# A change to a kernel

A Trainium2 kernel in raw Bass. Each change is traced through the code before it is run; then its result is given, and at the end why.

## The kernel

This version passes the check below. Parts that the changes do not touch are left out, as marked.

~~~python
from contextlib import ExitStack
import concourse.bass as bass
import numpy as np
from concourse import mybir
def adaln_block(nc, x_d, wq_d, bq_d, wk_d, bk_d, wv_d, bv_d, wo_d, bo_d,
                w1_d, b1_d, w2_d, b2_d, gw_d, gb_d, temp_d, c_d, wmod_d, out_d):
    F32, BF16, U32, F32R = mybir.dt.float32, mybir.dt.bfloat16, mybir.dt.uint32, mybir.dt.float32r
    ALU, ACT, AX = mybir.AluOpType, mybir.ActivationFunctionType, mybir.AxisListType
    ds = bass.ds
    P = 128
    B, S, D = x_d.shape
    E, _, F = w1_d.shape
    H, DK = 16, D // 16
    MOD = 6
    G = 512
    GT = G // P
    KG = S // G
    NG = B * KG
    QT = S // P
    FC = F // P
    SLOTS = 8
    ITERS = B * H // SLOTS
    AHEAD = 2
    QUAD = 4
    NPART = 3
    PAIRS = 6
    ROWS = PAIRS * DK
    SHIFT = 2 * ROWS
    NT = B * QT
    KROWS = SHIFT + NPART
    HW = 16
    OUTS = B * H // 2
    RING = 4
    PV, MISC = 6, 7
    W_LOADS = 13
    SCALE = 1.0 / float(np.sqrt(DK))
    EPS = 1e-5
    ctx = ExitStack()
    with ctx:
        def sb(name, shape, dt=F32):
            return ctx.enter_context(nc.sbuf_tensor(name, shape, dt))
        def sem(name):
            return ctx.enter_context(nc.semaphore(name))
        x_sb = sb("x_sb", [P, NG, GT, D])
# ... lines 45 to 47 left out
        ident = sb("ident", [P, P])
# ... lines 49 to 53 left out
        wo_ga = sb("wo_ga", [P, B, D])
# ... lines 55 to 73 left out
        o_st = qf
        oT = kf
# ... lines 76 to 78 left out
        def placed_in(stack):
            return lambda name, shape, dt=F32: stack.enter_context(nc.sbuf_tensor(name, shape, dt))
        with ExitStack() as attention_phase:
            sa = placed_in(attention_phase)
            o_all = sa("o_all", [P, OUTS, GT, KG, 2 * DK])
            v_all = sa("v_all", [P, B * H * QT * DK])
            q_stack = sa("q_stack", [P, SLOTS, S], BF16)
            k_stack = sa("k_stack", [P, SLOTS // 2, S], BF16)
# ... lines 87 to 131 left out
        psum = ctx.enter_context(nc.psum_tensor("psum", [P, 8 * 512], F32))
        def bank(n, k=1):
            return psum[:, n * 512:(n + k) * 512]
        q_dram = nc.dram_tensor("q_dram", (B * H, DK, NPART, S), BF16, kind="Internal").ap()
        k_dram = nc.dram_tensor("k_dram", (B * H, DK, NPART, S), BF16, kind="Internal").ap()
# ... lines 137 to 142 left out
        stats_done, var_ready, rstd_ready, xn_ready, xT_ready, hT_ready = (
            sem(n) for n in ("stats_done", "var_ready", "rstd_ready", "xn_ready", "xT_ready", "hT_ready"))
# ... lines 145 to 151 left out
        st_ready, exp_done, mx_ready, mx_free, k_chain, nmax_split, nmaxT_ready, nmaxT_evac = (
            sem(n) for n in ("st_ready", "exp_done", "mx_ready", "mx_free", "k_chain", "nmax_split", "nmaxT_ready", "nmaxT_evac"))
        pv_done, pv_evac, oT_ready, rsum_ready, o_done, v_staged = (
            sem(n) for n in ("pv_done", "pv_evac", "oT_ready", "rsum_ready", "o_done", "v_staged"))
        o_staged, xg_ready, ao_ready, ao_evac, y_mm, x2_ready = (
            sem(n) for n in ("o_staged", "xg_ready", "ao_ready", "ao_evac", "y_mm", "x2_ready"))
# ... lines 158 to 169 left out
        def wait_apart(eng, semaphore, value):
            eng.wait_ge(semaphore, value)
            eng.sem_inc(waits_apart, 1)
# ... lines 173 to 176 left out
        def _(sp):
# ... lines 178 to 197 left out
            def store_parts(g):
                b, k = g // KG, g % KG
                for split, parts, dram, written in ((q_split, q_parts, q_dram, q_written),
                                                    (k_split, k_parts, k_dram, k_written)):
                    sp.wait_ge(split, 2 + g + 1)
                    rows = dram[b * H:(b + 1) * H, :, :, k * G:(k + 1) * G]
                    sp.dma_start(rows.rearrange("h d n t -> (h d) n t"), parts[:, k, :, :]).then_inc(written[k], 16)
            STACK = [(0, 3, 0), (3, 2, 1), (5, 1, 2)]
            def load_q(i, s):
                r = (s % 2) * ROWS
                for at, n, _ in STACK:
                    src = q_dram[ds(i * SLOTS + s, 1), :, 0:n, :].rearrange("a d n t -> (a d) n t")
                    sp.dma_start(q_stack[r + at * DK:r + (at + n) * DK, s, :], src).then_inc(q_loaded[s], 16)
            def load_k(i, s):
                r = (s % 2) * ROWS
                for at, n, part in STACK:
                    src = k_dram[ds(i * SLOTS + s, 1), :, part:part + 1, :].rearrange("a d n t -> (a d) n t")
                    sp.dma_start(k_stack[r + at * DK:r + (at + n) * DK, s // 2, :],
                                 src.broadcast_to([DK, n, S])).then_inc(k_loaded[s // 2], 16)
            for g in range(NG):
                store_parts(g)
# ... lines 219 to 232 left out
            def store_shift(m_count, s):
                sp.wait_ge(nmaxT_evac, 1 + m_count)
                sp.dma_start(q_stack[SHIFT:KROWS, s, :], nmaxT[:, s, :]).then_inc(shift_loaded[s], 16)
            for s in range(AHEAD - 1):
                store_shift(s + 1, s)
            def attention(i, first=False, last=False):
                for s in range(SLOTS):
                    if s == 0:
                        for n, src in enumerate((w1_d[ds(i, 1), :, :].rearrange("e d f -> (e d) f"),
                                                 w2_d[ds(i, 1), :, :].rearrange("e (c f) d -> (e f) c d", f=P))):
                            dst = w12_raw[:, n, :]
                            sp.wait_ge(w_split, i + 1)
                            sp.dma_start(dst if n == 0 else dst.rearrange("p (c d) -> p c d", c=FC), src)\
                              .then_inc(w12_loaded, 16)
                    if not last or s <= SLOTS - AHEAD:
                        store_shift(SLOTS * i + s + AHEAD, (s + AHEAD - 1) % SLOTS)
                    if not last:
                        sp.wait_ge(st_ready, SLOTS * 16 * i + 16 * (s + 1))
                        load_q(i + 1, s)
                        if s % 2:
                            load_k(i + 1, s - 1)
                            load_k(i + 1, s)
            attention(0, first=True)
            with sp.Fori(1, ITERS - 1) as i:
                attention(i)
            attention(ITERS - 1, last=True)
            with sp.Fori(0, NG) as g:
                sp.wait_ge(out_ready, 1 + g + 1)
                sp.dma_start(out_v[ds(g, 1), :, :, :].rearrange("g p t d -> (g p) (t d)"),
# ... lines 262 to 264 left out
        def _(pool):
# ... lines 266 to 269 left out
            def link(ins):
                chain[0] += 1
                ins.then_inc(pool_chain, 1)
                pool.wait_ge(pool_chain, chain[0])
# ... lines 274 to 280 left out
            for c in range(2):
                link(nc.gpsimd.affine_select(out=to_rows[:, :, :], in_=to_rows[:, :, :], compare_op=ALU.not_equal,
                                             fill=1.0, base=-2 * 32 * c, pattern=[[-32, 2], [-1, 2 * HW]],
                                             channel_multiplier=1))
            nc.gpsimd.memset(mhalf[:, :], -0.5).then_inc(consts_made, 1)
            pool.wait_ge(consts_made, 1)
            for n, (part, value) in enumerate(((q_stack[:, :, :], 0.0), (k_stack[SHIFT:P, :, :], 1.0),
# ... lines 288 to 294 left out
            def rstd_of(count):
                pool.wait_ge(var_ready, count)
                link(nc.gpsimd.tensor_scalar(vareps[:, :], var[:, 3, :], EPS, None, ALU.add))
                for part in (slice(0, KG * GT), slice(KG * GT, NT)):
                    nc.gpsimd.tensor_tensor(rstd[:, part], vareps[:, part], mhalf[:, part],
                                            ALU.pow).then_inc(rstd_ready, 1)
            rstd_of(1)
            with pool.Fori(0, B) as b:
                for k in range(KG):
# ... lines 304 to 308 left out
                    wait_apart(pool, k_chain, g * 2 + 1)
                    nc.gpsimd.tensor_copy(part[1], kf[:, k, :]).then_inc(k_chain, 1)
                    pool.wait_ge(k_chain, g * 2 + 2)
                    nc.gpsimd.tensor_tensor(part[2], kf[:, k, :], part[1], ALU.subtract).then_inc(k_split, 1)
            def stage_v(i, quad, pv_count):
                wait_apart(pool, pv_done, pv_count)
                W = QUAD * QT * DK
                v_v = v_all[:, ds(i * 2 * W + quad * W, W)].rearrange("p (s a k d) -> p a s k d", a=2, k=QT, d=DK)
                for a in range(2):
                    ins = nc.gpsimd.tensor_copy(v_stage[:, quad * QUAD + a:(quad + 1) * QUAD:2, :, a * HW:a * HW + DK],
                                                v_v[:, a, :, :, :])
                ins.then_inc(v_staged, 1)
            def split_max(m, s):
                wait_apart(pool, mx_free, 2 + QT * (m + 1))
                r1, r2 = nmax_r[:, s, 0, :], nmax_r[:, s, 1, :]
                part = [nmax_p[:, s, n, :] for n in range(NPART)]
                nc.gpsimd.tensor_copy(part[0], nmax[:, s, :]).then_inc(sm_chain, 1)
                wait_apart(pool, sm_chain, 4 * m + 1)
                nc.gpsimd.tensor_tensor(r1, nmax[:, s, :], part[0], ALU.subtract).then_inc(sm_chain, 1)
                wait_apart(pool, sm_chain, 4 * m + 2)
                nc.gpsimd.tensor_copy(part[1], r1).then_inc(sm_chain, 1)
                wait_apart(pool, sm_chain, 4 * m + 3)
                nc.gpsimd.tensor_tensor(r2, r1, part[1], ALU.subtract).then_inc(sm_chain, 1)
                wait_apart(pool, sm_chain, 4 * m + 4)
                nc.gpsimd.tensor_copy(part[2], r2).then_inc(nmax_split, 1)
            pool.wait_ge(v_evac, 2 + NG)
            stage_v(0, 0, RING)
            for m in range(AHEAD):
                split_max(m, m)
            def attention(i, first=False, last=False):
                for s in range(SLOTS):
                    if s == 0:
                        stage_v(i, 1, RING + QT * SLOTS * i)
                    if not last or s < SLOTS - AHEAD:
                        split_max(SLOTS * i + s + AHEAD, (s + AHEAD) % SLOTS)
                    if s == 2:
                        for t in range(GT):
                            xt = x_sb[:, ds(i, 1), t, :].rearrange("p a d -> p (a d)")
                            ins = nc.gpsimd.tensor_tensor(
                                xt, xt, gaboB[:, ds(i // KG, 1), :].rearrange("p a d -> p (a d)"), ALU.add)
                        ins.then_inc(xg_ready, 1)
                    if s == 5:
                        pool.wait_ge(w12_loaded, 32 * (i + 1))
                        for n, w in enumerate((w1, w2)):
                            high, low = (w[:, j, ds(i, 1), :].rearrange("p a f -> p (a f)") for j in range(2))
                            nc.gpsimd.tensor_copy(high, w12_raw[:, n, :]).then_inc(ws_chain, 1)
                            pool.wait_ge(ws_chain, 2 * i + n + 1)
                            ins = nc.gpsimd.tensor_tensor(low, w12_raw[:, n, :], high.bitcast(F32), ALU.subtract)
                        ins.then_inc(w_split, 1)
                    if s == QUAD and not last:
                        stage_v(i + 1, 0, RING + QT * (SLOTS * i + QUAD))
            attention(0, first=True)
            with pool.Fori(1, ITERS - 1) as i:
                attention(i)
            attention(ITERS - 1, last=True)
            HALF_OUTS = H // 2
            pool.wait_ge(o_done, 1 + OUTS)
            with pool.Fori(0, B) as b:
                for k in range(KG):
                    g = b * KG + k
                    wait_apart(pool, ao_ready, (b + 1) * KG)
                    for t in range(GT):
                        last = nc.gpsimd.tensor_copy(
                            o_st[:, k, t * D:(t + 1) * D].rearrange("p (a e) -> p a e", a=HALF_OUTS),
                            o_all[:, ds(b * HALF_OUTS, HALF_OUTS), t, k, :])
                    last.then_inc(o_staged, 1)
            rstd_of(2)
            with pool.Fori(0, B) as b:
                for k in range(KG):
                    g = b * KG + k
                    pool.wait_ge(h2_ready, 2 + g + 1)
                    one = [h2[:, j, ds(g * G, G)] for j in range(2)]
                    nc.gpsimd.tensor_tensor(one[1], hT[:, k, :], one[0].bitcast(F32), ALU.subtract).then_inc(h2_low, 1)
            link(nc.gpsimd.memset(sel[:, :, :], 0.0))
            for n in range(NPART):
                link(nc.gpsimd.affine_select(out=sel[:, :, :], in_=sel[:, :, :], compare_op=ALU.not_equal, fill=1.0,
                                             base=-n * E, pattern=[[-1, E], [0, P]], channel_multiplier=1))
            nc.gpsimd.memset(wT_parts[:, :], 0.0).then_inc(sel_ready, 1)
            with pool.Fori(0, NG) as g:
                for e in range(E):
# ... lines 389 to 394 left out
        def _(act):
# ... lines 396 to 414 left out
            def modulate(g, k, b):
                wait_apart(act, xT_ready, 2 + g + 1)
                nc.scalar.activation(hT[:, k, :], bank(k), ACT.Identity,
                                     bias=mod_c[:, 0, ds(b, 1)], scale=mod_c[:, 1, ds(b, 1)]).then_inc(hT_ready, 1)
            def project(g, k, b):
                for mm_done, split, written, full, parts, src, bias, evac in (
                        (q_mm, q_split, q_written, qf, q_parts, 2, bq, q_evac),
                        (k_mm, k_split, k_written, kf, k_parts, 4, bk, k_evac)):
                    act.wait_ge(mm_done, g + 1)
                    act.wait_ge(split, g + 1)
                    nc.scalar.activation(full[:, k, :], bank(src + k), ACT.Identity, bias=bias[:, :])
                    act.wait_ge(written[k], (b + 1) * 16)
                    nc.scalar.activation(parts[:, k, 0, :], bank(src + k), ACT.Identity,
                                         bias=bias[:, :]).then_inc(evac, 1)
# ... lines 429 to 437 left out
            def evac_shift(m, s):
                act.wait_ge(nmaxT_ready, m + 1)
                nc.scalar.activation(nmaxT[:, s, :], bank(MISC)[0:NPART * QT, 0:P // 2].bitcast(BF16),
                                     ACT.Copy).then_inc(nmaxT_evac, 1)
            def evac_pv(n, s):
                act.wait_ge(pv_done, RING + QT * n)
                nc.scalar.activation(pv_sb[:, s // 2 % 2, :], bank(PV), ACT.Copy).then_inc(pv_evac, 1)
            for m in range(AHEAD - 1):
                evac_shift(m, m)
            def attention(i, first=False, last=False):
                for s in range(SLOTS):
                    n = SLOTS * i + s
                    for kt in range(QT):
                        act.wait_ge(pv_done, QT * n + kt + 1)
                        for half in range(2):
                            if kt == 1 and half == 1 and s % 2 == 0 and not (first and s == 0):
                                evac_pv(n, (s - 2) % SLOTS)
                            if kt == 3 and half == 1 and (not last or s <= SLOTS - AHEAD):
                                evac_shift(n + AHEAD - 1, (s + AHEAD - 1) % SLOTS)
                            act.wait_ge(st_ready, 16 * n + 2 * kt + half + 1)
                            nc.scalar.activation(probs[:, kt % RING, half * 512:(half + 1) * 512], bank(half),
                                                 ACT.Exp, scale=SCALE).then_inc(exp_done, 1)
                if last:
                    evac_pv(SLOTS * i + SLOTS, SLOTS - 2)
            attention(0, first=True)
            with act.Fori(1, ITERS - 1) as i:
                attention(i)
            attention(ITERS - 1, last=True)
            with act.Fori(0, B) as b:
                for k in range(KG):
                    g = b * KG + k
                    act.wait_ge(ao_ready, KG + g + 1)
                    nc.scalar.activation(oT[:, k, :], bank(k), ACT.Copy).then_inc(ao_evac, 1)
            with act.Fori(0, B) as b:
                for k in range(KG):
                    g = b * KG + k
# ... lines 474 to 477 left out
                    nc.scalar.activation(h2[:, 0, ds(g * G, G)], bank(4 + k), ACT.Identity,
                                         bias=mod_c[:, 3, ds(b, 1)], scale=mod_c[:, 4, ds(b, 1)]).then_inc(h2_ready, 1)
            def hidden(g, e):
                unit = g * E + e
# ... lines 482 to 493 left out
            def weights_out(g, e):
                unit = g * E + e
                act.wait_ge(wb_mm, unit + 1)
                act.wait_ge(y2_evac, unit + 1)
                nc.scalar.activation(w_bc[:, e % 2, :], bank(6), ACT.Copy).then_inc(wb_evac, 1)
            def experts(g):
                for e in range(E):
                    hidden(g, e)
                    weights_out(g, e)
                    if e == 1:
                        gate(g - 1)
            def gate(g):
                wait_apart(act, y2_evac, 2 + (g + 1) * E)
                nc.scalar.activation(acc_gb[:, :], acc[:, :], ACT.Copy,
                                     scale=gb_c[:, 0, ds(g // KG, 1)]).then_inc(gated, 1)
# ... lines 509 to 526 left out
        def _(dve):
# ... lines 528 to 538 left out
            def link(ins):
                chain[0] += 1
                ins.then_inc(dve_chain, 1)
                dve.wait_ge(dve_chain, chain[0])
# ... lines 543 to 566 left out
                    link(nc.vector.scalar_tensor_tensor(dst, t0, -1.0, t1, ALU.add, ALU.mult))
            def rows(g, t):
                return x_sb[:, ds(g, 1), t, :].rearrange("p a d -> p (a d)")
            def row_stats(g):
                for t in range(GT):
                    ins = nc.vector.bn_stats(stats[:, ds(g * GT + t, 1), :].rearrange("p a n -> p (a n)"), rows(g, t))
                return ins
            def row_moments():
                m0, v0, m1, v1 = (stats[:, :, n] for n in (1, 2, 4, 5))
                link(nc.vector.tensor_tensor(mean[:, :], m0, m1, ALU.add))
                link(nc.vector.tensor_tensor(var[:, 0, :], m0, m1, ALU.subtract))
                link(nc.vector.tensor_tensor(var[:, 1, :], v0, v1, ALU.add))
                link(nc.vector.tensor_tensor(var[:, 2, :], var[:, 0, :], var[:, 0, :], ALU.mult))
                link(nc.vector.tensor_scalar(var[:, 0, :], var[:, 2, :], 0.25, None, ALU.mult))
                nc.vector.scalar_tensor_tensor(var[:, 3, :], var[:, 1, :], 1.0 / D, var[:, 0, :],
                                               ALU.mult, ALU.add).then_inc(var_ready, 1)
                link(nc.vector.tensor_scalar(mean[:, :], mean[:, :], 0.5, None, ALU.mult))
            def normalise_rows(g, k, done, transposed):
                dve.wait_ge(transposed, g + 1)
                for t in range(GT):
                    one = [a[:, ds(g * GT + t, 1)] for a in (mean, rstd)]
                    ins = nc.vector.tensor_scalar(xn[:, k, t, :], rows(g, t), one[0], one[1], ALU.subtract, ALU.mult)
                ins.then_inc(done, 1)
            silu_and_gates()
            for half in range(2):
                dve.wait_ge(x_loaded[half], 16)
                with dve.Fori(half * B // 2, (half + 1) * B // 2) as b:
                    for k in range(KG):
                        ins = row_stats(b * KG + k)
                    ins.then_inc(stats_done, KG)
            dve.wait_ge(stats_done, NG)
            row_moments()
            dve.wait_ge(w_loaded, W_LOADS * 16)
# ... lines 600 to 605 left out
            HQ = H * QT * DK
# ... lines 607 to 623 left out
            def qkv_rows(g, k):
                normalise_rows(g, k, xn_ready, xT_ready)
# ... lines 626 to 634 left out
            def reduce_max(m, s, qt):
                dve.wait_ge(mx_ready, QT * m + qt + 1)
                nc.vector.tensor_reduce(nmax[:, s, qt:qt + 1], bank(2 + 2 * (qt % 2), 2), AX.X, ALU.max,
                                        negate=True).then_inc(mx_free, 1)
            def row_sums(m, s):
                dve.wait_ge(oT_ready, m + 1)
                o_ps = bank(MISC)[:, 0:GT * 4 * HW].rearrange("p (x e) -> p x e", e=HW)
                nc.vector.reciprocal(rsum[:, s // 2 % 2, :], o_ps[:, :, DK]).then_inc(rsum_ready, 1)
            def normalise(m, s):
                dve.wait_ge(rsum_ready, m + 1)
                o_ps = bank(MISC)[:, 0:GT * 4 * HW].rearrange("p (x e) -> p x e", e=HW)
                nc.vector.tensor_tensor(
                    o_all[:, ds(m, 1), :, :, :].rearrange("p o t k (a d) -> p (o t k a) d", a=2),
                    o_ps[:, :, 0:DK],
                    rsum[:, s // 2 % 2, :].rearrange("p (x a) -> p x a", a=1).broadcast_to([P, 4 * GT, DK]),
                    ALU.mult).then_inc(o_done, 1)
            for m in range(AHEAD):
                for qt in range(QT):
                    reduce_max(m, m, qt)
            def attention(i, first=False, last=False):
                for s in range(SLOTS):
                    for kt in range(QT):
                        if not last or s < SLOTS - AHEAD:
                            reduce_max(SLOTS * i + s + AHEAD, (s + AHEAD) % SLOTS, kt)
                        if s % 2 == 0 and not (first and s == 0):
                            m = SLOTS // 2 * i + s // 2 - 1
                            if kt == 4:
                                row_sums(m, (s - 2) % SLOTS)
                            if kt == 5:
                                normalise(m, (s - 2) % SLOTS)
                if last:
                    row_sums(OUTS - 1, SLOTS - 2)
                    normalise(OUTS - 1, SLOTS - 2)
            attention(0, first=True)
            with dve.Fori(1, ITERS - 1) as i:
                attention(i)
            attention(ITERS - 1, last=True)
            with dve.Fori(0, B) as b:
                for k in range(KG):
                    g = b * KG + k
                    dve.wait_ge(y_mm, g + 1)
                    dve.wait_ge(xg_ready, g + 1)
                    xg = x_sb[:, ds(g, 1), :, :].rearrange("p a t d -> p (a t d)")
                    nc.vector.tensor_tensor(xg, bank(2 + k), xg, ALU.add).then_inc(x2_ready, 1)
                    wait_apart(dve, x2_ready, 2 + g + 1)
                    row_stats(g).then_inc(stats_done, 1)
            dve.wait_ge(stats_done, 2 * NG)
            row_moments()
            dve.wait_ge(rstd_ready, 3)
            def h2_rows(g, k):
                normalise_rows(g, k, xn2_ready, x2T_ready)
            def router(g, k):
                dve.wait_ge(g_mm, g + 1)
                nc.vector.tensor_tensor(logits[:, ds(g * GT, GT), :],
                                        bank(6 + k)[:, 0:GT * E].rearrange("p (t e) -> p t e", e=E),
                                        gbiasB[:, :].rearrange("p (a e) -> p a e", a=1).broadcast_to([P, GT, E]),
                                        ALU.add).then_inc(g_evac, 1)
            h2_rows(0, 0)
            h2_rows(1, 1)
# ... lines 694 to 712 left out
            def low_part(g, e):
                dve.wait_ge(gelu_done, 4 + (g * E + e + 1) * FC)
                u = (e % 2) * FC + FC - 1
                nc.vector.tensor_tensor(hid_hl[:, 1, u, :], hid[:, FC - 1, :], hid_hl[:, 0, u, :].bitcast(F32),
                                        ALU.subtract).then_inc(low_dve, 1)
# ... lines 718 to 723 left out
            def each(a):
                return a.rearrange("p (t a) -> p t a", a=1).broadcast_to([P, NT, E])
# ... lines 726 to 755 left out
            def finish(g):
                dve.wait_ge(outT_mm, g + 1)
                dve.wait_ge(out_stored, (g + 1) * 16)
                nc.vector.tensor_tensor(out_sb[:, :, :].rearrange("p t d -> p (t d)"), bank(7),
                                        x_sb[:, ds(g, 1), :, :].rearrange("p a t d -> p (a t d)"),
                                        ALU.add).then_inc(out_ready, 1)
            def experts(g, start=0):
                for e in range(start, E):
                    if e == 2 and start:
                        combine(0, 0)
                    combine(g if e else g - 1, (e - 1) % E)
                    low_part(g, e)
                    if e == 3 and not start:
                        finish(g - 1)
# ... lines 770 to 776 left out
        def _(pe):
# ... lines 778 to 797 left out
            def transpose_rows(g, k, base, ready, read, done):
                pe.wait_ge(ready, g + 1)
                pe.wait_ge(read, g + 1)
                for t in range(GT):
                    ins = nc.tensor.transpose(bank(base + k)[:, t * P:(t + 1) * P], xn[:, k, t, :], ident[:, :])
                ins.then_inc(done, 1)
            def qkv(g, k):
                pe.wait_ge(hT_ready, 2 + g + 1)
                pe.wait_ge(q_evac, g + 1)
                mm(bank(2 + k), wT[:, 0, :], hT[:, k, :], start=True, stop=True).then_inc(q_mm, 1)
                pe.wait_ge(k_evac, g + 1)
                mm(bank(4 + k), wT[:, 1, :], hT[:, k, :], start=True, stop=True).then_inc(k_mm, 1)
                pe.wait_ge(v_evac, g + 1)
                for t in range(GT):
                    ins = mm(bank(6 + k)[:, t * D:(t + 1) * D], hT[:, k, t * P:(t + 1) * P], wT[:, 2, :],
                             start=True, stop=True)
                ins.then_inc(v_mm, 1)
            def x_rows(g, k):
                transpose_rows(g, k, 0, xn_ready, hT_ready, xT_ready)
# ... lines 817 to 828 left out
            def scores_for_max(i, s, m, qt, halves=(0, 1)):
                if qt == 0 and 0 in halves:
                    pe.wait_ge(q_loaded[s], 3 * 16 * (i + 1))
                    pe.wait_ge(k_loaded[s // 2], 2 * 3 * 16 * (i + 1))
                if 0 in halves:
                    pe.wait_ge(mx_free, QT * m + qt + 1)
                for half in halves:
                    last = mm(bank(2 + 2 * (qt % 2) + half), q_stack[0:SHIFT, s, qt * P:(qt + 1) * P],
                              k_stack[0:SHIFT, s // 2, half * 512:(half + 1) * 512], start=True, stop=True)
                if 1 in halves:
                    last.then_inc(mx_ready, 1)
            def scores(i, s, kt, half):
                n = SLOTS * i + s
                if kt == 0 and half == 0:
                    pe.wait_ge(shift_loaded[s], 16 * (i + 1))
                pe.wait_ge(exp_done, 16 * n + 2 * kt + half + 1)
                mm(bank(half), k_stack[0:KROWS, s // 2, kt * P:(kt + 1) * P],
                   q_stack[0:KROWS, s, half * 512:(half + 1) * 512], start=True, stop=True).then_inc(st_ready, 1)
            def transpose_shift(m, s, o_count):
                pe.wait_ge(nmax_split, m + 1)
                pe.wait_ge(o_done, 1 + o_count)
                pe.wait_ge(nmaxT_evac, 1 + m)
                nc.tensor.transpose(bank(MISC)[0:NPART * QT, 0:P // 2].bitcast(BF16),
                                    nmax_p[:, s, :, :].rearrange("p n t -> p (n t)"), ident_b[:, :])\
                  .then_inc(nmaxT_ready, 1)
            def transpose_out(m, s, shift_count):
                pe.wait_ge(pv_evac, 1 + m + 1)
                pe.wait_ge(nmaxT_evac, 1 + shift_count)
                pe.wait_ge(o_done, 1 + m)
                for t in range(GT):
                    last = mm(bank(MISC)[:, t * 4 * HW:(t + 1) * 4 * HW], pv_sb[:, s // 2 % 2, t * P:(t + 1) * P],
                              to_rows[:, :, :].rearrange("p h e -> p (h e)"), start=True, stop=True)
                last.then_inc(oT_ready, 1)
            def pv(i, s, kt):
                n = SLOTS * i + s
                pe.wait_ge(exp_done, 2 + 16 * n + 2 * kt + 4)
                if kt == 0:
                    if s % 2 == 0:
                        pe.wait_ge(pv_evac, 1 + SLOTS // 2 * i + s // 2)
                    if s % QUAD == 0:
                        pe.wait_ge(v_staged, 2 * i + s // QUAD + 1)
                for c in range(2):
                    for h in range(2):
                        j = 2 * c + h
                        last = mm(bank(PV)[32 * j:32 * j + 32, :], v_stage[:, s, kt + c, :],
                                  probs[:, (kt + c) % RING, h * 512:(h + 1) * 512], start=kt == 0 and s % 2 == 0, stop=kt == QT - 2 and s % 2 == 1)
                last.then_inc(pv_done, 2)
# ... lines 876 to 878 left out
                    scores_for_max(0, m, m, qt)
                if m:
                    transpose_shift(m - 1, m - 1, 0)
            def attention(i, first=False, last=False):
                for s in range(SLOTS):
                    n = SLOTS * i + s
                    def ahead(qt, *halves):
                        if not last or s < SLOTS - AHEAD:
                            scores_for_max(i + (s + AHEAD) // SLOTS, (s + AHEAD) % SLOTS, n + AHEAD, qt, halves)
                    for kt in range(0, QT, 2):
                        scores(i, s, kt, 0)
                        ahead(kt, 0, 1)
                        ahead(kt + 1, 0)
                        scores(i, s, kt, 1)
                        ahead(kt + 1, 1)
                        scores(i, s, kt + 1, 0)
                        if kt == 2 and (not last or s <= SLOTS - AHEAD):
                            outs = SLOTS // 2 * i + (s - 1) // 2
                            transpose_shift(n + AHEAD - 1, (s + AHEAD - 1) % SLOTS, 0 if first and s == 0 else outs)
                        if kt:
                            pv(i, s, kt - 2)
                        elif not (first and s == 0):
                            pv(i if s else i - 1, (s - 1) % SLOTS, QT - 2)
                        scores(i, s, kt + 1, 1)
                        if kt == 2 and s % 2 == 0 and not (first and s == 0):
                            transpose_out(SLOTS // 2 * i + s // 2 - 1, (s - 2) % SLOTS,
                                          min(n + AHEAD, B * H) if last else n + AHEAD)
                if last:
                    pv(i, SLOTS - 1, QT - 2)
                    transpose_out(OUTS - 1, SLOTS - 2, B * H)
            attention(0, first=True)
            with pe.Fori(1, ITERS - 1) as i:
                attention(i)
            attention(ITERS - 1, last=True)
            pe.wait_ge(o_done, 1 + OUTS)
            with pe.Fori(0, B) as b:
                for k in range(KG):
                    g = b * KG + k
                    pe.wait_ge(o_staged, g + 1)
                    pe.wait_ge(ao_evac, g + 1)
                    for t in range(GT):
                        last = nc.tensor.transpose(bank(k)[:, t * P:(t + 1) * P], o_st[:, k, t * D:(t + 1) * D],
                                                   ident[:, :])
                    last.then_inc(ao_ready, 1)
                    pe.wait_ge(ao_evac, 2 + g + 1)
                    pe.wait_ge(x2_ready, g + 1)
                    for t in range(GT):
                        last = mm(bank(2 + k)[:, t * D:(t + 1) * D], oT[:, k, t * P:(t + 1) * P],
                                  wo_ga[:, ds(b, 1), :].rearrange("p a d -> p (a d)"),
                                  start=True, stop=True)
                    last.then_inc(y_mm, 1)
            def h2_rows(g, k):
                transpose_rows(g, k, 4, xn2_ready, h2_ready, x2T_ready)
            def router(g, k):
                pe.wait_ge(h2_ready, 2 + g + 1)
                pe.wait_ge(g_evac, g + 1)
                for t in range(GT):
                    ins = mm(bank(6 + k)[:, t * E:(t + 1) * E], hT[:, k, t * P:(t + 1) * P], gate_w[:, :],
                             start=True, stop=True)
                ins.then_inc(g_mm, 1)
# ... lines 939 to 950 left out
            PASSES = ((0, 0), (1, 0), (0, 1))
            def up(g, e):
                for fc in range(FC):
                    n = e * FC + fc
                    pe.wait_ge(gelu_done, g * E * FC + n + 1)
                    for j, (a, b) in enumerate(PASSES):
                        ins = mm(bank(n % 4), w1[:, a, e, fc * P:(fc + 1) * P], h2[:, b, ds(g * G, G)],
                                 start=j == 0, stop=j == 2)
                    ins.then_inc(h_mm, 1)
            def weigh(g, e):
                pe.wait_ge(wb_evac, g * E + e + 1)
                mm(bank(6), sel[:, e, :], wT_parts[:, ds(g * G, G)], start=True, stop=True).then_inc(wb_mm, 1)
# ... lines 963 to 975 left out
            def rows_again(g):
                pe.wait_ge(gated, 1 + g + 1)
                pe.wait_ge(out_ready, g + 1)
                for t in range(GT):
                    ins = nc.tensor.transpose(bank(7)[:, t * P:(t + 1) * P], acc_gb[:, t * P:(t + 1) * P], ident[:, :])
                ins.then_inc(outT_mm, 1)
            def experts(g, start=0):
                for e in range(start, E):
                    up(g, e)
                    weigh(g, e)
                    down(g if e else g - 1, (e - 1) % E)
                    if e == 2 and not start:
                        rows_again(g - 1)
# ... lines 989 to 1009 left out
_INS = ["L0_attn_x", "L0_attn_Wq", "L0_attn_bq", "L0_attn_Wk", "L0_attn_bk", "L0_attn_Wv", "L0_attn_bv",
        "L0_attn_Wo", "L0_attn_bo", "L0_ffn_W1", "L0_ffn_b1", "L0_ffn_W2", "L0_ffn_b2", "L0_ffn_gate_w",
        "L0_ffn_gate_b", "L0_ffn_temperature", "L0_c", "L0_wmod"]
def kernel(**inputs):
# ... lines 1014 to 1019 left out
    for name in _INS:
# ... lines 1021 to 1024 left out
        args.append(nc.dram_tensor(f"in_{name}", a.shape, _mybir.dt.from_np(a.dtype), kind="ExternalInput").ap())
    shape = inputs["L0_attn_x"].shape
    out = nc.dram_tensor("out_0", shape, _mybir.dt.float32, kind="ExternalOutput").ap()
# ... lines 1028 to 1031 left out
~~~

## The check

Each version is built for the chip and then run in the instruction-level simulator with its race detector on. The run must end, and the outputs must be finite and agree with the reference within bounds. A version can fail by a data race, a semaphore race, a deadlock, NaN or inf, wrong values, a read of memory that it has not written, or a refusal by the build. The simulator fills memory that was never written with NaN and refuses most reads of bytes that still belong to an earlier tile.

## Change 1, to the kernel above

~~~diff
--- before.py
+++ after.py
@@ -80,7 +80,7 @@
             return lambda name, shape, dt=F32: stack.enter_context(nc.sbuf_tensor(name, shape, dt))
         with ExitStack() as attention_phase:
             sa = placed_in(attention_phase)
-            o_all = sa("o_all", [P, OUTS, GT, KG, 2 * DK])
+            o_all = sa("o_all", [P, OUTS + 1, KG, GT, 2 * DK])
             v_all = sa("v_all", [P, B * H * QT * DK])
             q_stack = sa("q_stack", [P, SLOTS, S], BF16)
             k_stack = sa("k_stack", [P, SLOTS // 2, S], BF16)
@@ -235,7 +235,7 @@
                 sp.dma_start(q_stack[SHIFT:KROWS, s, :], nmaxT[:, s, :]).then_inc(shift_loaded[s], 16)
             for s in range(AHEAD - 1):
                 store_shift(s + 1, s)
-            def attention(i, first=False, last=False):
+            def attention(i, first=False, last=False, outs=False):
                 for s in range(SLOTS):
                     if s == 0:
                         for n, src in enumerate((w1_d[ds(i, 1), :, :].rearrange("e d f -> (e d) f"),
@@ -253,9 +253,10 @@
                             load_k(i + 1, s - 1)
                             load_k(i + 1, s)
             attention(0, first=True)
-            with sp.Fori(1, ITERS - 1) as i:
-                attention(i)
-            attention(ITERS - 1, last=True)
+            attention(1)
+            with sp.Fori(2, ITERS - 1) as i:
+                attention(i, outs=True)
+            attention(ITERS - 1, last=True, outs=True)
             with sp.Fori(0, NG) as g:
                 sp.wait_ge(out_ready, 1 + g + 1)
                 sp.dma_start(out_v[ds(g, 1), :, :, :].rearrange("g p t d -> (g p) (t d)"),
@@ -335,13 +336,15 @@
             stage_v(0, 0, RING)
             for m in range(AHEAD):
                 split_max(m, m)
-            def attention(i, first=False, last=False):
+            def attention(i, first=False, last=False, outs=False):
                 for s in range(SLOTS):
                     if s == 0:
                         stage_v(i, 1, RING + QT * SLOTS * i)
                     if not last or s < SLOTS - AHEAD:
                         split_max(SLOTS * i + s + AHEAD, (s + AHEAD) % SLOTS)
-                    if s == 2:
+                    if outs and s == 1:
+                        stage_out(i - KG, 0, KG + i - KG)
+                    if s == 6:
                         for t in range(GT):
                             xt = x_sb[:, ds(i, 1), t, :].rearrange("p a d -> p (a d)")
                             ins = nc.gpsimd.tensor_tensor(
@@ -357,22 +360,24 @@
                         ins.then_inc(w_split, 1)
                     if s == QUAD and not last:
                         stage_v(i + 1, 0, RING + QT * (SLOTS * i + QUAD))
+            def stage_out(g, slot, transposed):
+                b = g // KG
+                HALF_OUTS = H // 2
+                wait_apart(pool, o_done, 1 + (b + 1) * HALF_OUTS)
+                wait_apart(pool, ao_ready, transposed)
+                W = KG * GT * 2 * DK
+                o_v = o_all[:, :, :, :, :].rearrange("p o k t e -> p (o k t e)")
+                src = o_v[:, ds(b * (HALF_OUTS * W - W) + g * (W // KG), HALF_OUTS * W)].rearrange(
+                    "p (o k x) -> p k o x", o=HALF_OUTS, k=KG)[:, 0, :, :]
+                nc.gpsimd.tensor_copy(o_st[:, slot, :].rearrange("p (t o e) -> p o t e", t=GT, o=HALF_OUTS),
+                                      src.rearrange("p o (t e) -> p o t e", t=GT)).then_inc(o_staged, 1)
             attention(0, first=True)
-            with pool.Fori(1, ITERS - 1) as i:
-                attention(i)
-            attention(ITERS - 1, last=True)
-            HALF_OUTS = H // 2
-            pool.wait_ge(o_done, 1 + OUTS)
-            with pool.Fori(0, B) as b:
-                for k in range(KG):
-                    g = b * KG + k
-                    wait_apart(pool, ao_ready, (b + 1) * KG)
-                    for t in range(GT):
-                        last = nc.gpsimd.tensor_copy(
-                            o_st[:, k, t * D:(t + 1) * D].rearrange("p (a e) -> p a e", a=HALF_OUTS),
-                            o_all[:, ds(b * HALF_OUTS, HALF_OUTS), t, k, :])
-                    last.then_inc(o_staged, 1)
-            rstd_of(2)
+            attention(1)
+            with pool.Fori(2, ITERS - 1) as i:
+                attention(i, outs=True)
+            attention(ITERS - 1, last=True, outs=True)
+            for k in range(KG):
+                stage_out(NG - KG + k, k, NG)
             with pool.Fori(0, B) as b:
                 for k in range(KG):
                     g = b * KG + k
@@ -442,9 +447,12 @@
             def evac_pv(n, s):
                 act.wait_ge(pv_done, RING + QT * n)
                 nc.scalar.activation(pv_sb[:, s // 2 % 2, :], bank(PV), ACT.Copy).then_inc(pv_evac, 1)
+            def evac_out(g, slot, from_bank):
+                act.wait_ge(ao_ready, KG + g + 1)
+                nc.scalar.activation(oT[:, slot, :], bank(from_bank), ACT.Copy).then_inc(ao_evac, 1)
             for m in range(AHEAD - 1):
                 evac_shift(m, m)
-            def attention(i, first=False, last=False):
+            def attention(i, first=False, last=False, outs=False):
                 for s in range(SLOTS):
                     n = SLOTS * i + s
                     for kt in range(QT):
@@ -452,6 +460,8 @@
                         for half in range(2):
                             if kt == 1 and half == 1 and s % 2 == 0 and not (first and s == 0):
                                 evac_pv(n, (s - 2) % SLOTS)
+                            if outs and s == 3 and kt == 6 and half == 1:
+                                evac_out(i - KG, 0, MISC)
                             if kt == 3 and half == 1 and (not last or s <= SLOTS - AHEAD):
                                 evac_shift(n + AHEAD - 1, (s + AHEAD - 1) % SLOTS)
                             act.wait_ge(st_ready, 16 * n + 2 * kt + half + 1)
@@ -460,14 +470,12 @@
                 if last:
                     evac_pv(SLOTS * i + SLOTS, SLOTS - 2)
             attention(0, first=True)
-            with act.Fori(1, ITERS - 1) as i:
-                attention(i)
-            attention(ITERS - 1, last=True)
-            with act.Fori(0, B) as b:
-                for k in range(KG):
-                    g = b * KG + k
-                    act.wait_ge(ao_ready, KG + g + 1)
-                    nc.scalar.activation(oT[:, k, :], bank(k), ACT.Copy).then_inc(ao_evac, 1)
+            attention(1)
+            with act.Fori(2, ITERS - 1) as i:
+                attention(i, outs=True)
+            attention(ITERS - 1, last=True, outs=True)
+            for k in range(KG):
+                evac_out(NG - KG + k, k, k)
             with act.Fori(0, B) as b:
                 for k in range(KG):
                     g = b * KG + k
@@ -567,8 +575,8 @@
                     link(nc.vector.scalar_tensor_tensor(dst, t0, -1.0, t1, ALU.add, ALU.mult))
             def rows(g, t):
                 return x_sb[:, ds(g, 1), t, :].rearrange("p a d -> p (a d)")
-            def row_stats(g):
-                for t in range(GT):
+            def row_stats(g, tiles=range(GT)):
+                for t in tiles:
                     ins = nc.vector.bn_stats(stats[:, ds(g * GT + t, 1), :].rearrange("p a n -> p (a n)"), rows(g, t))
                 return ins
             def row_moments():
@@ -644,18 +652,31 @@
                 dve.wait_ge(rsum_ready, m + 1)
                 o_ps = bank(MISC)[:, 0:GT * 4 * HW].rearrange("p (x e) -> p x e", e=HW)
                 nc.vector.tensor_tensor(
-                    o_all[:, ds(m, 1), :, :, :].rearrange("p o t k (a d) -> p (o t k a) d", a=2),
+                    o_all[:, ds(m, 1), :, :, :].rearrange("p o k t (a d) -> p (o k t a) d", a=2),
                     o_ps[:, :, 0:DK],
                     rsum[:, s // 2 % 2, :].rearrange("p (x a) -> p x a", a=1).broadcast_to([P, 4 * GT, DK]),
                     ALU.mult).then_inc(o_done, 1)
+            def residual(g, from_bank):
+                dve.wait_ge(y_mm, g + 1)
+                dve.wait_ge(xg_ready, g + 1)
+                xg = x_sb[:, ds(g, 1), :, :].rearrange("p a t d -> p (a t d)")
+                nc.vector.tensor_tensor(xg, bank(from_bank), xg, ALU.add).then_inc(x2_ready, 1)
             for m in range(AHEAD):
                 for qt in range(QT):
                     reduce_max(m, m, qt)
-            def attention(i, first=False, last=False):
+            def attention(i, first=False, last=False, outs=False):
                 for s in range(SLOTS):
                     for kt in range(QT):
                         if not last or s < SLOTS - AHEAD:
                             reduce_max(SLOTS * i + s + AHEAD, (s + AHEAD) % SLOTS, kt)
+                        if outs and s == 5 and kt == 7:
+                            residual(i - KG, MISC)
+                        if outs and s == 7 and kt >= GT:
+                            if kt == GT:
+                                wait_apart(dve, x2_ready, 2 + i - KG + 1)
+                            ins = row_stats(i - KG, [kt - GT])
+                            if kt == QT - 1:
+                                ins.then_inc(stats_done, 1)
                         if s % 2 == 0 and not (first and s == 0):
                             m = SLOTS // 2 * i + s // 2 - 1
                             if kt == 4:
@@ -666,18 +687,15 @@
                     row_sums(OUTS - 1, SLOTS - 2)
                     normalise(OUTS - 1, SLOTS - 2)
             attention(0, first=True)
-            with dve.Fori(1, ITERS - 1) as i:
-                attention(i)
-            attention(ITERS - 1, last=True)
-            with dve.Fori(0, B) as b:
-                for k in range(KG):
-                    g = b * KG + k
-                    dve.wait_ge(y_mm, g + 1)
-                    dve.wait_ge(xg_ready, g + 1)
-                    xg = x_sb[:, ds(g, 1), :, :].rearrange("p a t d -> p (a t d)")
-                    nc.vector.tensor_tensor(xg, bank(2 + k), xg, ALU.add).then_inc(x2_ready, 1)
-                    wait_apart(dve, x2_ready, 2 + g + 1)
-                    row_stats(g).then_inc(stats_done, 1)
+            attention(1)
+            with dve.Fori(2, ITERS - 1) as i:
+                attention(i, outs=True)
+            attention(ITERS - 1, last=True, outs=True)
+            for k in range(KG):
+                g = NG - KG + k
+                residual(g, 2 + k)
+                dve.wait_ge(x2_ready, 2 + g + 1)
+                row_stats(g).then_inc(stats_done, 1)
             dve.wait_ge(stats_done, 2 * NG)
             row_moments()
             dve.wait_ge(rstd_ready, 3)
@@ -856,7 +874,7 @@
                 pe.wait_ge(nmaxT_evac, 1 + shift_count)
                 pe.wait_ge(o_done, 1 + m)
                 for t in range(GT):
-                    last = mm(bank(MISC)[:, t * 4 * HW:(t + 1) * 4 * HW], pv_sb[:, s // 2 % 2, t * P:(t + 1) * P],
+                    last = mm(bank(MISC)[:, 0:GT * 4 * HW].rearrange("p (h t e) -> p h t e", h=2, t=GT)[:, :, t, :], pv_sb[:, s // 2 % 2, t * P:(t + 1) * P],
                               to_rows[:, :, :].rearrange("p h e -> p (h e)"), start=True, stop=True)
                 last.then_inc(oT_ready, 1)
             def pv(i, s, kt):
@@ -879,7 +897,19 @@
                     scores_for_max(0, m, m, qt)
                 if m:
                     transpose_shift(m - 1, m - 1, 0)
-            def attention(i, first=False, last=False):
+            def features_first(g, slot, to_bank):
+                pe.wait_ge(o_staged, g + 1)
+                for t in range(GT):
+                    ins = nc.tensor.transpose(bank(to_bank)[:, t * P:(t + 1) * P], o_st[:, slot, t * D:(t + 1) * D],
+                                              ident[:, :])
+                ins.then_inc(ao_ready, 1)
+            def project_out(g, slot, to_bank):
+                pe.wait_ge(ao_evac, 2 + g + 1)
+                for t in range(GT):
+                    ins = mm(bank(to_bank)[:, t * D:(t + 1) * D], oT[:, slot, t * P:(t + 1) * P],
+                             wo_ga[:, ds(g // KG, 1), :].rearrange("p a d -> p (a d)"), start=True, stop=True)
+                ins.then_inc(y_mm, 1)
+            def attention(i, first=False, last=False, outs=False):
                 for s in range(SLOTS):
                     n = SLOTS * i + s
                     def ahead(qt, *halves):
@@ -892,9 +922,13 @@
                         scores(i, s, kt, 1)
                         ahead(kt + 1, 1)
                         scores(i, s, kt + 1, 0)
+                        if outs and kt == 2 and s == 4:
+                            pe.wait_ge(ao_evac, 2 + i - KG + 1)
+                        if outs and kt == 2 and s == 6:
+                            pe.wait_ge(x2_ready, 2 + i - KG + 1)
                         if kt == 2 and (not last or s <= SLOTS - AHEAD):
-                            outs = SLOTS // 2 * i + (s - 1) // 2
-                            transpose_shift(n + AHEAD - 1, (s + AHEAD - 1) % SLOTS, 0 if first and s == 0 else outs)
+                            read = SLOTS // 2 * i + (s - 1) // 2
+                            transpose_shift(n + AHEAD - 1, (s + AHEAD - 1) % SLOTS, 0 if first and s == 0 else read)
                         if kt:
                             pv(i, s, kt - 2)
                         elif not (first and s == 0):
@@ -903,30 +937,25 @@
                         if kt == 2 and s % 2 == 0 and not (first and s == 0):
                             transpose_out(SLOTS // 2 * i + s // 2 - 1, (s - 2) % SLOTS,
                                           min(n + AHEAD, B * H) if last else n + AHEAD)
+                        if outs and kt == 4 and s in (3, 5):
+                            pe.wait_ge(nmaxT_evac, 1 + n + AHEAD)
+                            pe.wait_ge(o_done, 1 + SLOTS // 2 * i + s // 2)
+                            if s == 3:
+                                features_first(i - KG, 0, MISC)
+                            else:
+                                project_out(i - KG, 0, MISC)
                 if last:
                     pv(i, SLOTS - 1, QT - 2)
                     transpose_out(OUTS - 1, SLOTS - 2, B * H)
             attention(0, first=True)
-            with pe.Fori(1, ITERS - 1) as i:
-                attention(i)
-            attention(ITERS - 1, last=True)
+            attention(1)
+            with pe.Fori(2, ITERS - 1) as i:
+                attention(i, outs=True)
+            attention(ITERS - 1, last=True, outs=True)
             pe.wait_ge(o_done, 1 + OUTS)
-            with pe.Fori(0, B) as b:
-                for k in range(KG):
-                    g = b * KG + k
-                    pe.wait_ge(o_staged, g + 1)
-                    pe.wait_ge(ao_evac, g + 1)
-                    for t in range(GT):
-                        last = nc.tensor.transpose(bank(k)[:, t * P:(t + 1) * P], o_st[:, k, t * D:(t + 1) * D],
-                                                   ident[:, :])
-                    last.then_inc(ao_ready, 1)
-                    pe.wait_ge(ao_evac, 2 + g + 1)
-                    pe.wait_ge(x2_ready, g + 1)
-                    for t in range(GT):
-                        last = mm(bank(2 + k)[:, t * D:(t + 1) * D], oT[:, k, t * P:(t + 1) * P],
-                                  wo_ga[:, ds(b, 1), :].rearrange("p a d -> p (a d)"),
-                                  start=True, stop=True)
-                    last.then_inc(y_mm, 1)
+            for k in range(KG):
+                features_first(NG - KG + k, k, k)
+                project_out(NG - KG + k, k, 2 + k)
             def h2_rows(g, k):
                 transpose_rows(g, k, 4, xn2_ready, h2_ready, x2T_ready)
             def router(g, k):
~~~

### Trace

1. Hunks in order.
 - `o_all` goes from `[P, OUTS, GT, KG, 2*DK]` to `[P, OUTS + 1, KG, GT, 2*DK]`.
 - SP: `attention` gains `outs`, iteration 1 is peeled, and `Fori` starts at 2.
 - Pool: `stage_out(i - KG, 0, i)` is added at s == 1, and the x_sb bias add moves from s == 2 to s == 6. The tail staging loop becomes two `stage_out` calls, and the line `rstd_of(2)` is removed.
 - Act: `evac_out` from bank MISC at s == 3, kt == 6. The tail becomes two calls from banks 0 and 1.
 - DVE: `row_stats` takes a tile list and `normalise` takes the new o_all order. `residual` is added at s == 5 and the statistics at s == 7. The tail is two groups.
 - PE: the output of `transpose_out` is strided by half. `features_first` and `project_out` are added at s = 3 and 5 in MISC, with extra waits at s = 4 and 6. The tail is two groups.

2. Sizes. DK = D//16, and the 512-column transposes into one bank fit D = 128, DK = 8. The pairs of 512 score columns give S = 1024, so QT = 8, KG = 2, GT = 4. ITERS = NG = 2B and OUTS = 8B. For trips, take B = 4: ITERS 8, OUTS 32. One extra out costs 2·4·16·4 = 512 bytes per partition; the total cannot be formed.

3. Does the flat view in `stage_out` address the right block? W = 128, W//KG = 64. For g = 2b + k the start is 896b + 64(2b + k) = 1024b + 64k, as wanted. For b = 3, k = 1 the slice is 3136..4160 of 33·128 = 4224 elements, in bounds. After `[:, 0, :, :]` the last read is 3136 + 896 = 4032 to 4096, inside out 31. The unwritten out 32 is never read. The destination `(t o e)` reproduces the old layout of o_st.

4. Does the producer's order match? `transpose_out` writes columns `(h t e)` with h = 2, t = 4, e = 32, where h is the half of S. `normalise` writes `(o k t a) d` in that same order. The reciprocals index the same x, so the layouts agree. The four matmuls fill disjoint columns with start=True and nothing accumulates.

5. Are outs complete when staged? At i = 2, g = 0, Pool waits `o_done` >= 1 + 8. Out 7 is normalised by DVE at i = 2, s = 0, kt = 5. PE produces it at s = 0, kt = 2, needing nothing from Pool's s = 1 staging. For i = 3 the same value already holds; i = 7 (g = 5) needs 25, supplied at i = 6, s = 0. No cycle here.

6. Reuse of o_st slot 0: Pool waits `ao_ready` >= i = KG + g, which, with KG starting credits, means the g earlier transposes are done. The tail waits for NG = 8 = 2 + 6, again all six. oT slot 0: Act writes it after `ao_ready` for g, which PE raises after `project_out(g - 1)`. The Trainium skill (TensorE) says matmuls start and complete in program order, so that earlier reader has ended.

7. Is MISC free at s = 3, kt = 4? The shift transpose of that slot is m = n + 1, issued at kt == 2; its evacuation brings `nmaxT_evac` to 1 + n + 2, exactly the added wait. `o_done` >= 1 + 4i + 1 covers the out transposed at s = 2; at s = 5 it is 1 + 4i + 2, the out of s = 4. So PE cannot meet an Act or DVE read of the bank there.

8. The next writer of MISC is at s = 4, kt = 2, behind `ao_evac` >= 2 + g + 1. After `project_out` it is at s = 6, kt = 2, behind `x2_ready` >= 2 + g + 1. Act's `evac_out` at kt == 6 waits for a transpose issued by PE at the end of its kt = 4 block, before PE needs the exponent Act has yet to do. DVE's `residual` at s = 5, kt = 7 likewise follows PE's kt = 4. For i = 7 (last), both s = 3 and 5 are <= 6, so the shift counts still arrive.

9. `residual(g)` waits `xg_ready` >= g + 1. The add for group i is now at s == 6 of iteration i, two iterations ahead of its reader; groups 6 and 7 are added at i = 6 and 7 before the tail. DVE and Pool touch different groups of x_sb. `row_stats` waits for its own residual, and `stats_done` gets NG + 6 + 2 = 2·NG.

10. Tail waits removed on PE: `ao_evac` >= g + 1, `x2_ready` >= g + 1. Banks 0 to 3 are each written once in the tail; `o_done` >= 1 + OUTS precedes, and the last out hangs on all exponents, the reduce_max readers being earlier still. The tail reaches `y_mm`, `x2_ready` and `stats_done` = 16.

11. What goes with the removed Pool line? `rstd_of(count)` does `pool.wait_ge(var_ready, count)`, then computes vareps, then two `tensor_tensor` pow instructions, each `.then_inc(rstd_ready, 1)`. Before the change, the calls were `rstd_of(1)` (values 1 and 2) and `rstd_of(2)` (3 and 4). After it only `rstd_of(1)` remains. The diff's added lines hold no other call, and no other printed line increments `rstd_ready`.

12. Is the second call still needed? DVE after the second `row_moments()` keeps `dve.wait_ge(rstd_ready, 3)`. Could 3 come from a starting credit? Two from the first call plus a credit would have let the old wait pass before the second rstd was computed, so the passing code's value 3 is the first half of the second call. The semaphore now ends at 2.

13. Consequence. DVE stops there; `h2_rows` never raises `xn2_ready`. PE's `transpose_rows` for x2 then never runs, Act never gets x2T, and Pool stops at `h2_ready` >= 3. SP waits on `out_ready`. Nothing can raise `rstd_ready`.

14. Weighing: steps 3 to 10 leave no race found in the interleaved output projection; its MISC handoffs are all counted. The missing second rstd computation is certain on every schedule, after attention and before any expert work. The forecast is a hang with DVE waiting for `rstd_ready` 3.

Verdict before the run: it deadlocks (chance of passing: 3 in 100).

### Result

The version deadlocked.

~~~text
DeadlockException: Deadlock detected!
simulate(): machine quiescent with 5 timeline(s) still parked — deadlock:
  The program has branches, so an instruction said to be still to come may never run.
  Core 0: DVE is stuck at I-5695 (EventSemaphore, just before kernel.py:596): rstd_ready (Sem117) is 2 and must be >= 3. Everything found on this core that adds to it has run; PL I-635 (TensorTensor, kernel.py:300) is the last in program order.
  Core 0: PL is stuck at I-10730 (FusedRegOps, just before kernel.py:386): h2_ready (Sem175) is 2 and must be >= 3. ACT I-3678 (Activation, kernel.py:486) would add 1, but comes 5 instructions after I-10761, where ACT is stuck; 1 more instruction would add to it.
  Core 0: SP is stuck at I-10695 (FusedRegOps, just before kernel.py:262): out_ready (Sem188) is 1 and must be >= 2. DVE I-6109 (TensorTensor, kernel.py:777) would add 1, but comes 195 instructions after I-5695, where DVE is stuck; 1 more instruction would add to it.
  Core 0: ACT is stuck at I-10761 (FusedRegOps, just before kernel.py:484): x2T_ready (Sem174) is 2 and must be >= 3. PE I-9661 (Matmult, kernel.py:820) would add 1, but comes 4 instructions after I-9657, where PE is stuck; 3 more instructions would add to it.
  Core 0: PE is stuck at I-9657 (EventSemaphore, just before kernel.py:820): xn2_ready (Sem173) is 0 and must be >= 1. DVE I-5699 (TensorScalarPtr, kernel.py:596) would add 1, but comes 4 instructions after I-5695, where DVE is stuck; 3 more instructions would add to it.
~~~

## Trying a fix

Steps 11 to 13 found it: DVE is stuck on `rstd_ready`, 2 where 3 is needed, because `rstd_of(2)` was removed from Pool; PE, ACT, PL and SP follow. Pool must compute the second rstd after its tail staging and before its `h2_ready` loop.

~~~diff
--- before.py
+++ after.py
@@ -379,4 +379,5 @@
             for k in range(KG):
                 stage_out(NG - KG + k, k, NG)
+            rstd_of(2)
             with pool.Fori(0, B) as b:
                 for k in range(KG):
~~~

The second `row_moments()` raises `var_ready` to 2, so the restored call can run and bring `rstd_ready` to 4, which covers the wait for 3. Both tail stagings precede it, so the statistics it needs do not depend on it. It adds no storage. The remaining risk is a race or a layout slip in the interleaved projection, whose outputs the hang kept from being compared. Chance of passing: 91 in 100.

The patched version passed the check.

The run confirms that the restored call ends the hang and that the outputs agree with the reference, all in the simulator, since the patched version was not run on a chip. The patch cures the fault, because `rstd` is computed again from the second statistics. It gives up no part of the interleaved projection. Lowering the wait for 3 instead would have let stale `rstd` values through.

## Why change 1 failed

The rule comes from the code and the message: a wait for a count that no instruction supplies never ends. Before the change, the deleted tail of the Pool program supplied both the count and the data, since `rstd_of(2)` followed its staging loop. A chip would be harmed too, since the same count is missing there and the kernel would time out; this was not run.

The trace in hindsight. The forecast of a hang was right, and steps 11 and 12 decided it. Step 13 lists the same downstream waits that the message prints. Step 2's B = 4 is an example value and its D = 128 an inference from the code; neither size is printed, and the verdict needs neither. The message shows DVE past its `2 * NG` wait on `stats_done`, so the interleaved projection of steps 5 to 10 ran through. The patched version keeps that projection and passed in the simulator, which bears out there the layout and the bank MISC handoffs.

To carry over. When a change replaces a whole tail block on one engine, list every call at its end and recount each semaphore those calls raise against the waits kept on the other engines.
